# FFN weight binarisation, units 8 to 31: the sign tile, its buffer and the waits on ACT, PE and DVE

A Trainium2 kernel in raw Bass, reviewed for correctness before it was run.

## The reference

~~~python
import numpy as np
import jax
import jax.numpy as jnp
def _softmax(x, axis=-1):
    return jax.nn.softmax(x, axis=axis)
def _gelu(x):
    return jax.nn.gelu(x, approximate=True)
def _silu(x):
    return jax.nn.silu(x)
def _sigmoid(x):
    return jax.nn.sigmoid(x)
def _layernorm(x, axis=-1, eps=1e-05):
    m = jnp.mean(x, axis=axis, keepdims=True)
    v = jnp.var(x, axis=axis, keepdims=True)
    return (x - m) / jnp.sqrt(v + eps)
def _scatter_add(tgt, idx, src, axis=0):
    return tgt.at[idx].add(src)
def _segment_sum(src, seg, n):
    return jax.ops.segment_sum(src, seg, n)
kernel_name = 'mk_decoder_preln_d1_seqx_r4_1e4f9d'
def setup_inputs(seed: int=0):
    np.random.seed(seed)
    _w = jnp.asarray
    def _rec_inputs():
        import jax
        import jax.numpy as jnp
        _rk = jax.random.key(seed)
        x = -0.000125 + 0.9999 * jax.random.normal(jax.random.fold_in(_rk, 1), (2, 512, 1024), jnp.float32)
        _lenS = 512 - jax.random.randint(jax.random.fold_in(_rk, 7), (2,), 0, max(1, 512 // 4) + 1, jnp.int32)
        _lenS2 = 1024 - jax.random.randint(jax.random.fold_in(_rk, 8), (2,), 0, max(1, 1024 // 4) + 1, jnp.int32)
        _ctx_4096P = jax.random.normal(jax.random.fold_in(_rk, 11), (2, 16, 1024), jnp.float32)
        _ctx_4096c = jax.random.dirichlet(jax.random.fold_in(_rk, 511), 0.3 * jnp.ones((16,), jnp.float32), (2, 1024))
        _ctx_4096t = jnp.einsum('bsk,bkd->bsd', _ctx_4096c, _ctx_4096P)
        _ctx_4096t = _ctx_4096t * jax.lax.rsqrt(jnp.mean(jnp.square(_ctx_4096t)) + 1e-12) * 0.953939
        ctx_4096 = -5.72187e-05 + 0.999849 * (_ctx_4096t + 0.3 * jax.random.normal(jax.random.fold_in(_rk, 611), (2, 1024, 1024), jnp.float32))
        return (x, ctx_4096)
    x, ctx_4096 = _rec_inputs()
    def _L0_attn_setup():
        import jax, jax.numpy as jnp
        import numpy as np
        HIDDEN = 1024
        NH = 32
        NKV = 8
        HD = 128
        GS = 128
        BASE = 10000.0
        B, S = (2, 512)
        def _dequant(codes, scales):
            w = codes.astype(jnp.float32) - 8.0
            return w * jnp.repeat(scales, GS, axis=0)
        def _rope(x):
            s, d = (x.shape[2], x.shape[3])
            pos = jnp.arange(s, dtype=jnp.float32)
            inv_freq = 1.0 / BASE ** (jnp.arange(0, d, 2, dtype=jnp.float32) / d)
            f = pos[:, None] * inv_freq[None, :]
            cos = jnp.cos(f)[None, None]
            sin = jnp.sin(f)[None, None]
            xe = x[..., ::2]
            xo = x[..., 1::2]
            re = xe * cos - xo * sin
            ro = xo * cos + xe * sin
            return jnp.stack([re, ro], axis=-1).reshape(x.shape)
        key = jax.random.key(seed)
        ks = jax.random.split(key, 9)
        def codes(k, i, o):
            return jax.random.randint(k, (i, o), 0, 16, dtype=jnp.int32)
        def scales(k, i, o):
            return jax.random.uniform(k, (i // GS, o), dtype=jnp.float32) * 0.02
        return {'hidden_states': jax.random.normal(ks[0], (B, S, HIDDEN), jnp.float32), 'q_codes': codes(ks[1], HIDDEN, NH * HD), 'q_scales': scales(ks[2], HIDDEN, NH * HD), 'k_codes': codes(ks[3], HIDDEN, NKV * HD), 'k_scales': scales(ks[4], HIDDEN, NKV * HD), 'v_codes': codes(ks[5], HIDDEN, NKV * HD), 'v_scales': scales(ks[6], HIDDEN, NKV * HD), 'o_codes': codes(ks[7], NH * HD, HIDDEN), 'o_scales': scales(ks[8], NH * HD, HIDDEN)}
    _L0_attn_all = _L0_attn_setup()
    _L0_attn_in = {k: v for k, v in _L0_attn_all.items() if k in ('q_codes', 'q_scales', 'k_codes', 'k_scales', 'v_codes', 'v_scales', 'o_codes', 'o_scales')}
    del _L0_attn_all
    def _L0_xattn_setup():
        import jax, jax.numpy as jnp
        import numpy as np
        QMIN = 0.0
        QMAX = 255.0
        def fake_quant(x, scale, zp):
            s = scale.reshape(())
            z = zp.reshape(())
            q = jnp.clip(jnp.round(x / s + z), QMIN, QMAX)
            return (q - z) * s
        key = jax.random.key(seed)
        k1, k2 = jax.random.split(key)
        B, M, K, N = (4, 512, 1024, 1024)
        x1 = jax.random.normal(k1, (B, M, K), dtype=jnp.float32)
        x2 = jax.random.normal(k2, (B, K, N), dtype=jnp.float32)
        x1_scale = jnp.full((1,), 8.0 / 255.0, dtype=jnp.float32)
        x1_zp = jnp.full((1,), 128.0, dtype=jnp.float32)
        x2_scale = jnp.full((1,), 8.0 / 255.0, dtype=jnp.float32)
        x2_zp = jnp.full((1,), 128.0, dtype=jnp.float32)
        return {'x1': x1, 'x2': x2, 'x1_scale': x1_scale, 'x1_zp': x1_zp, 'x2_scale': x2_scale, 'x2_zp': x2_zp}
    _L0_xattn_all = _L0_xattn_setup()
    _L0_xattn_in = {k: v for k, v in _L0_xattn_all.items() if k in ('x1_scale', 'x1_zp', 'x2_scale', 'x2_zp')}
    del _L0_xattn_all
    def _L0_ffn_setup():
        import jax, jax.numpy as jnp
        import numpy as np
        IN_CHN = 1024
        OUT_CHN = 1024
        def binarize_weights(weight):
            scale = jax.lax.stop_gradient(jnp.mean(jnp.abs(weight), axis=1, keepdims=True))
            bin_no_grad = scale * jnp.sign(weight)
            clipped = jnp.clip(weight, -1.0, 1.0)
            return jax.lax.stop_gradient(bin_no_grad) - jax.lax.stop_gradient(clipped) + clipped
        key = jax.random.key(seed)
        kx, kw = jax.random.split(key)
        x = jax.random.normal(kx, (4, 512, IN_CHN), dtype=jnp.float32)
        weight = jax.random.uniform(kw, (OUT_CHN, IN_CHN), dtype=jnp.float32) * 0.001
        return {'x': x, 'weight': weight}
    _L0_ffn_all = _L0_ffn_setup()
    _L0_ffn_in = {k: v for k, v in _L0_ffn_all.items() if k in ('weight',)}
    del _L0_ffn_all
    return {'x': x, 'ctx_4096': ctx_4096, 'L0_attn_q_codes': _L0_attn_in['q_codes'], 'L0_attn_q_scales': _L0_attn_in['q_scales'], 'L0_attn_k_codes': _L0_attn_in['k_codes'], 'L0_attn_k_scales': _L0_attn_in['k_scales'], 'L0_attn_v_codes': _L0_attn_in['v_codes'], 'L0_attn_v_scales': _L0_attn_in['v_scales'], 'L0_attn_o_codes': _L0_attn_in['o_codes'], 'L0_attn_o_scales': _L0_attn_in['o_scales'], 'L0_xattn_x1_scale': _L0_xattn_in['x1_scale'], 'L0_xattn_x1_zp': _L0_xattn_in['x1_zp'], 'L0_xattn_x2_scale': _L0_xattn_in['x2_scale'], 'L0_xattn_x2_zp': _L0_xattn_in['x2_zp'], 'L0_ffn_weight': _L0_ffn_in['weight']}
def reference(x, ctx_4096, L0_attn_q_codes, L0_attn_q_scales, L0_attn_k_codes, L0_attn_k_scales, L0_attn_v_codes, L0_attn_v_scales, L0_attn_o_codes, L0_attn_o_scales, L0_xattn_x1_scale, L0_xattn_x1_zp, L0_xattn_x2_scale, L0_xattn_x2_zp, L0_ffn_weight):
    import jax
    import jax.numpy as jnp
    def _L0_attn_ref(hidden_states, q_codes, q_scales, k_codes, k_scales, v_codes, v_scales, o_codes, o_scales):
        import jax, jax.numpy as jnp
        import numpy as np
        HIDDEN = 1024
        NH = 32
        NKV = 8
        HD = 128
        GS = 128
        BASE = 10000.0
        B, S = (2, 512)
        def _dequant(codes, scales):
            w = codes.astype(jnp.float32) - 8.0
            return w * jnp.repeat(scales, GS, axis=0)
        def _rope(x):
            s, d = (x.shape[2], x.shape[3])
            pos = jnp.arange(s, dtype=jnp.float32)
            inv_freq = 1.0 / BASE ** (jnp.arange(0, d, 2, dtype=jnp.float32) / d)
            f = pos[:, None] * inv_freq[None, :]
            cos = jnp.cos(f)[None, None]
            sin = jnp.sin(f)[None, None]
            xe = x[..., ::2]
            xo = x[..., 1::2]
            re = xe * cos - xo * sin
            ro = xo * cos + xe * sin
            return jnp.stack([re, ro], axis=-1).reshape(x.shape)
        b, s, _ = hidden_states.shape
        q = hidden_states @ _dequant(q_codes, q_scales)
        k = hidden_states @ _dequant(k_codes, k_scales)
        v = hidden_states @ _dequant(v_codes, v_scales)
        q = q.reshape(b, s, NH, HD).transpose(0, 2, 1, 3)
        k = k.reshape(b, s, NKV, HD).transpose(0, 2, 1, 3)
        v = v.reshape(b, s, NKV, HD).transpose(0, 2, 1, 3)
        q = _rope(q)
        k = _rope(k)
        rf = NH // NKV
        k = jnp.repeat(k, rf, axis=1)
        v = jnp.repeat(v, rf, axis=1)
        scale = HD ** (-0.5)
        causal = jnp.tril(jnp.ones((s, s), dtype=bool))
        mask = jnp.where(causal, 0.0, -jnp.inf).astype(q.dtype)
        scores = jnp.einsum('bhqd,bhkd->bhqk', q, k) * scale + mask[None, None]
        attn = jax.nn.softmax(scores, axis=-1)
        out = jnp.einsum('bhqk,bhkd->bhqd', attn, v)
        out = out.transpose(0, 2, 1, 3).reshape(b, s, NH * HD)
        return out @ _dequant(o_codes, o_scales)
    def _L0_xattn_ref(x1, x2, x1_scale, x1_zp, x2_scale, x2_zp):
        import jax, jax.numpy as jnp
        import numpy as np
        QMIN = 0.0
        QMAX = 255.0
        def fake_quant(x, scale, zp):
            s = scale.reshape(())
            z = zp.reshape(())
            q = jnp.clip(jnp.round(x / s + z), QMIN, QMAX)
            return (q - z) * s
        q1 = fake_quant(x1, x1_scale, x1_zp)
        q2 = fake_quant(x2, x2_scale, x2_zp)
        return jnp.matmul(q1, q2)
    def _L0_ffn_ref(x, weight):
        import jax, jax.numpy as jnp
        import numpy as np
        IN_CHN = 1024
        OUT_CHN = 1024
        def binarize_weights(weight):
            scale = jax.lax.stop_gradient(jnp.mean(jnp.abs(weight), axis=1, keepdims=True))
            bin_no_grad = scale * jnp.sign(weight)
            clipped = jnp.clip(weight, -1.0, 1.0)
            return jax.lax.stop_gradient(bin_no_grad) - jax.lax.stop_gradient(clipped) + clipped
        bw = binarize_weights(weight)
        return jnp.einsum('bsi,oi->bso', x, bw)
    x = x + _L0_attn_ref(_layernorm(x, axis=-1), L0_attn_q_codes, L0_attn_q_scales, L0_attn_k_codes, L0_attn_k_scales, L0_attn_v_codes, L0_attn_v_scales, L0_attn_o_codes, L0_attn_o_scales)
    x = x + _L0_xattn_ref(_layernorm(x, axis=-1), ctx_4096, L0_xattn_x1_scale, L0_xattn_x1_zp, L0_xattn_x2_scale, L0_xattn_x2_zp)
    x = x + _L0_ffn_ref(_layernorm(x, axis=-1), L0_ffn_weight)
    return x
_drawn_inputs = setup_inputs
def setup_inputs(seed=0):
    import zlib
    import numpy as np
    out = dict(_drawn_inputs(seed))
    spreads = {}
    factors = {}
    for name, (base, spread) in spreads.items():
        noise = np.random.default_rng([zlib.crc32(name.encode()), seed]).standard_normal(out[name].shape)
        drawn = base * np.exp(spread * noise) if base else spread * noise
        out[name] = jnp.asarray(drawn.astype(out[name].dtype))
    for name, factor in factors.items():
        out[name] = (out[name] * factor).astype(out[name].dtype)
    return out
~~~

## The kernel before

This version passed the check below.

Parts that the change does not touch are left out, as marked.

~~~python
from contextlib import ExitStack
import numpy as np
import concourse.bass as bass
from concourse import mybir
ALU = mybir.AluOpType
ACT = mybir.ActivationFunctionType
AX_X = mybir.AxisListType.X
F32 = mybir.dt.float32
F16 = mybir.dt.float16
BF16 = mybir.dt.bfloat16
I32 = mybir.dt.int32
U8 = mybir.dt.uint8
P = 128
B, S, D = 2, 512, 1024
NH, NKV, HD, GS = 32, 8, 128, 128
RF = NH // NKV
TT = B * S // P
TB = S // P
KB = D // P
CTX = 1024
NB = D // S
EPS = 1e-5
LN_AT_ONCE = 4
CODE_ZERO = 8.0
SOFT_SCALE = float(HD) ** -0.5
MASKED = -1e30
MAX_FROM = 3e38
QMAX = 255.0
Q_MID = 128.0
TINY = 2.0 ** -60
H_UP = 2.0 ** 10
W_UP = 2.0 ** 12
K_UP = W_UP / 4
Q_UP = W_UP * SOFT_SCALE * 4
P_UP = 2.0 ** 15
O_UP = 2.0 ** 6
F_UP = 2.0 ** 14
PIECE = 512
CHUNK = 8 * PIECE
KV_STREAM = 4 * 8
SLOTS = B * RF
N_SLOTS = NKV * SLOTS
FIRST_PIECES = 2 * B
N_CUT = NH * B
STREAM_FIRST = KV_STREAM + FIRST_PIECES
NEXT_FROM = SLOTS // 2
Q_AHEAD = 2
N_EXACT = 3
RATIO_STEPS = 3 * N_EXACT + 1
EXACT = N_EXACT * P
Q_LEAD = 3
K_TILES = B * NKV
V_TILES = 2 * TT
K_RING = 4
K_BY_ACT = 2
K_BY_DVE = KB - K_BY_ACT
V_ORDER = [0, 1, 2, 3, 8, 9, 10, 11, 4, 5, 6, 7, 12, 13, 14, 15]
V_ALONE = 8
V_STAGES = 8
K_STAGES = 4
V_HERE = V_TILES - 2
BESIDE = [("V", n) for n in range(V_ALONE, V_HERE)] + [("Q", b) for b in range(B)]
PAIRS = K_TILES
Q_TURN_AT = {PAIRS - 3: 0, PAIRS - 1: 1}
Q_SUM_AT = PAIRS - 2
# ... lines 66 to 70 left out
K_LEAD = 3
K_ORDER = ([(h, 0) for h in range(K_LEAD)] + [(0, 1), (1, 1)]
           + [t for h in range(K_LEAD, NKV) for t in ((h, 0), (h - 1, 1))] + [(NKV - 1, 1)])
K_PLACE = [0, 4, 1, 5, 2, 6, 3, 7]
K_AHEAD = 12
K_CUT_AHEAD = K_AHEAD // 2 - 1
Q_CUT_AT = {5 + 2 * n: n for n in range(FIRST_PIECES)}
ABS_FROM = 3
ABS_AT = {x: (2 * (x - ABS_FROM), 2 * (x - ABS_FROM) + 1) for x in range(ABS_FROM, ABS_FROM + KB)}
TABLE_AT = 3
RATIO_FROM = 4
CB = D // P
UNITS = CB // B
O_LAG = 3
V_SLOTS = [(0, 2, 3, 5, 7), (7, 7, 8, 10, 12), (12, 12, 15, 16, 16)]
O_BACK = UNITS * O_LAG
N_UNITS = NH * CB
RING = 2
H3_BY_PE = 1
I1_BY_PE = 3
ADD_PARTS = 4
WF_PAIRS = KB // 2
WF_UNITS = WF_PAIRS * KB
WF_W = 2 * P
WF_FROM = (NKV - WF_PAIRS + 1) * SLOTS
def wf_late(p):
    if p < KB:
        return p
    return p - WF_FROM + KB - 1 if p > WF_FROM else None
def wf_early(p):
    if p < KB:
        return p + 1 if p + 1 < KB else None
    return p - WF_FROM + KB if p >= WF_FROM else None
def wf_loads(p):
    if p == 0:
        return [1, 2]
    if p < KB:
        return [p + 2]
    u = p - WF_FROM + KB + 1
    return [u] if p > WF_FROM and u < WF_UNITS else []
TWO_FROM = N_UNITS - CB
LATE_UNITS = range(3, UNITS)
# ... lines 113 to 128 left out
SCALE_ROW = KV_STREAM
O_ROWS = [(0, 8, 1, 4), (4, 12, 2, 56), (60, 124, 1, 4)]
CTX_GROUPS = B * KB // 4
SCORE_UNITS = [[(3, 0)], [(2, 0), (0, 384)], [(1, 0)]]
SCORE_AT = {0: 0, 1: 128, 2: 384, 3: 768}
SCORE_COL = {3: 0, 2: 1, 0: 2, 1: 3}
PROB_W = 1280
TURN_STEP = 3
TURN_BLOCKS = 3 * TURN_STEP + TB
TURN_W = TURN_BLOCKS * P
TURN_PARTS = [(2, 3), (0, 1)]
TURN_RUNS = [[(2, 4)], [(0, 1), (1, 2)]]
TURNED = 16 * 2 * len(TURN_PARTS)
def build(nc, x_in, ctx_in, codes, scales, q_scales, q_scalars, ffn_w, rope_cos, rope_sin, ident_in, mask_in, out):
    with ExitStack() as ctx:
        def sb(name, shape, dt):
            return ctx.enter_context(nc.sbuf_tensor(name, shape, dt))
        def psum(name):
            return ctx.enter_context(nc.psum_tensor(name, [P, 2, 512], F32))
        def sem(name):
            return ctx.enter_context(nc.semaphore(name))
# ... lines 150 to 180 left out
        sums = sb("sums", [P, 8], F32)
        wf_mean = sb("wf_mean", [P, 2, KB], F32)
        def words(t, pattern, rows):
            return t.rearrange(pattern).bitcast(F32).rearrange("p (r n) -> p r n", r=rows)
# ... lines 185 to 195 left out
        wf_words = w_b[:, 0, CHUNK // 2:CHUNK].bitcast(F32)
        wf_halves = w_b[:, 0, CHUNK - 2 * WF_W:CHUNK].rearrange("p (l n) -> p l n", l=2)
        prob16 = w_b[:, 1, 0:2 * TURN_W].rearrange("p (l n) -> p l n", l=2)
        i1 = w_b[:, 1, 0:2 * D].bitcast(BF16).rearrange("p (r n) -> p r n", r=2)
# ... lines 200 to 221 left out
            r = m % V_STAGES
            return v_flat[:, NKV // 2 + r // 2, r % 2 * B * S:(r % 2 + 1) * B * S].bitcast(F32)
        def v_piece(m, l):
            return v_weights[m // 8][:, l, m % 8 * PIECE:(m % 8 + 1) * PIECE]
        def k_codes(head, kb, n=P):
            at = K_PLACE[head] % 4 * KB * P + kb * P
            return w_a[:, K_PLACE[head] // 4, at:at + n]
        def k_sum_of(m, j):
            return prob[:, j * S:(j + 1) * S] if m % 2 == 0 else x_acc[:, 5, j * S:(j + 1) * S]
        def h_half(t, l):
            return x_acc[:, t, :].bitcast(F16)[:, l * D:(l + 1) * D]
        def k_part(m, l):
            head, b = K_ORDER[m]
            return k_sb[:, head, l, b * S:(b + 1) * S]
        def q_rot(p):
            return work[:, p, 0:S] if known(p) and p < Q_AHEAD else rot[:, :]
        def q_swap_of(p):
            return work[:, p, S:2 * S] if known(p) and p < Q_AHEAD else swapped[:, :]
        late_swap, late_rot = (x_acc[:, 7, j * S:(j + 1) * S] for j in range(2))
        def k_scale_of(m, kb):
            n = 2 * K_ORDER[m][0] + kb // 4
            return k_scale[:, kb % 4, n:n + 1]
        def v_part(n, l):
            i = V_ORDER[n]
            return v_sb[:, i // TT * RF:(i // TT + 1) * RF, l, i % TT, :]
        def bw_pair(q, l):
            if q == 0:
                return w_a[:, l, CHUNK // 2:CHUNK].rearrange("p (j n) -> p j n", j=2)
            return (k_sb[:, :, :, :], v_sb[:, :, :, :, :].rearrange("p h j t d -> p h j (t d)"))[l][
                :, NKV - WF_PAIRS - 1 + q, :, :]
        def wf_place(u):
            if u == 0:
                return ctx_raw[:, 0:WF_W], ctx_raw[:, WF_W:2 * WF_W]
            return wf_words[:, u % 2 * WF_W:(u % 2 + 1) * WF_W], wf_words[:, 2 * WF_W:3 * WF_W]
        def i2_tile(m):
            return i2_place[(m // 2) % 2][:, m // 4, m % 2, :]
        def x1_rows(t, h=None):
            c0, c1 = (0, CB) if h is None else (h * UNITS, (h + 1) * UNITS)
            return x_acc[:, c0:c1, t * P:(t + 1) * P]
        def by_block(row):
            return row.rearrange("p (k t) -> p k t", t=P)
        proj_ps, out_ps, score_ps, side_ps = psum("proj_ps"), psum("out_ps"), psum("score_ps"), psum("side_ps")
        o_banks = [proj_ps, out_ps]
        q_ps, pv_ps = side_ps[:, 0, :], side_ps[:, 1, :]
        def h_bank(t):
            return (side_ps, score_ps)[t % 2]
        def v_bank(n):
            return (out_ps if n in (2, 3) else side_ps if n in (6, 7) else proj_ps)[:, n % 2, :]
        def k_bank(n):
            return (out_ps, score_ps)[n % K_RING // 2][:, n % 2, :]
        def q_bank(p):
            if isinstance(p, int) and p < FIRST_PIECES:
                return (q_ps, pv_ps, q_ps, out_ps[:, 1, :])[p]
            return q_ps
        def late_unit(k):
            return (stage_s[:, :, :], stage_o[:, :, :].bitcast(F32))[k % 2]
        def col_ps(b, h):
            return [q_ps, score_ps[:, 0, :], score_ps[:, 1, :], q_ps][b * NB + h]
        x_landed = [sem(f"x_landed{t}") for t in range(TT)]
        const_landed = sem("const_landed")
        rope_landed = sem("rope_landed")
# ... lines 283 to 346 left out
        ao_hi = sem("ao_hi")
        ao_ready = sem("ao_ready")
        o_done = sem("o_done")
        o_added = sem("o_added")
# ... lines 351 to 367 left out
        wf_clipped = sem("wf_clipped")
        wf_signed = sem("wf_signed")
        wf_diff = sem("wf_diff")
        wf_added = sem("wf_added")
        wf_hi = sem("wf_hi")
# ... lines 373 to 416 left out
        def each_group(eng, body):
# ... lines 418 to 420 left out
            for g in range(CTX_GROUPS + 1, NKV):
                body(g)
        end_var, end_tmp = pv_ps[:, 0:LN_AT_ONCE], pv_ps[:, LN_AT_ONCE:2 * LN_AT_ONCE]
        def x1_codes(t):
            return xn[t % 2][:, 0:D // 4].bitcast(U8)
# ... lines 426 to 431 left out
        def _(sp):
# ... lines 433 to 514 left out
            def load_wf(u):
                q, t = divmod(u, KB)
                if u >= 3:
                    sp.wait_ge(wf_added, u - 1)
                sp.dma_start(wf_place(u)[0], wf_rows[t][:, q * WF_W:(q + 1) * WF_W]).then_inc(wf_landed[u % 2], 16)
            def turn_wf(u):
                q, t = divmod(u, KB)
# ... lines 522 to 527 left out
            def body(g, with_ctx=False):
                for i in range(SLOTS):
# ... lines 530 to 539 left out
                    if known(p) and p == N_SLOTS - 1:
                        sp.wait_ge(q_done, N_SLOTS)
                        load_xs(0)
                        load_xs(1)
# ... lines 544 to 576 left out
        def _(pe):
# ... lines 578 to 602 left out
            def v_group(n, kb):
                c, j = divmod(V_ORDER[n], TT)
                pe.wait_ge(v_cut, 8 * c + kb + 1)
                if kb == 0:
# ... lines 607 to 610 left out
                    if n == 2:
                        pe.wait_ge(k_scale_ready, 1)
                    elif n in (4, 5, 8, 9):
                        pe.wait_ge(v_ready, n - 3)
                    elif n >= 10:
                        pe.wait_ge(v_ready, n - 1)
                mm = three_products(v_bank(n), lambda l: hT[:, l, kb, j * P:(j + 1) * P],
# ... lines 618 to 635 left out
            def turn_scales():
                pe.wait_ge(scale_rows_landed, 32)
                pe.wait_ge(h_ready, 2 * TB)
                for c in range(UNITS):
                    mm = pe.transpose(pv_ps[:, c * P:(c + 1) * P], scale_rows[:, c * P:(c + 1) * P], ident[:, :])
                mm.then_inc(rows_turned, 1)
            def q_exact(g, i, e):
# ... lines 643 to 657 left out
            def q_part(g, i, kbs):
# ... lines 659 to 661 left out
                if known(p) and p < Q_AHEAD and kbs[0] % 4 == 0:
                    pe.wait_ge(piece_done, kbs[0] // 4 + 1)
                elif kbs[0] == first:
                    pe.wait_ge(piece_done, g * SLOTS + (2 * h + 2))
                if kbs[0] == first:
                    if known(p) and p == 0:
                        pe.wait_ge(h_ready, 2 * TB)
                    elif known(p) and p == 1:
                        pe.wait_ge(o_table_ready, 1)
                    elif known(p) and p < FIRST_PIECES:
                        pe.wait_ge(q_summed, 1)
                    else:
# ... lines 674 to 713 left out
                            q_part(0, n, range(f % KB, f % KB + 1))
            def v_blocks(a, z):
                for n in range(a, z):
                    v_group(V_HERE + n // KB, n % KB)
            def scores(p, i, g, u, part=slice(None)):
                b, r = i % B, score_bank(i, u)
                if u == 0:
                    if known(p) and p == 0:
                        pe.wait_ge(k_ready, K_ORDER.index((0, 1)) + 1)
                        pe.wait_ge(k_first, K_TILES * K_BY_ACT)
                        pe.wait_ge(k_rest, K_TILES * K_BY_DVE)
                    if known(p) and p == SLOTS - 1:
                        pe.wait_ge(k_ready, K_TILES)
                    pe.wait_ge(q_ready, p + 1)
                units = SCORE_UNITS[u][part]
                if units[0] == SCORE_UNITS[u][0] and not (known(p) and 3 * p + u < 2):
                    pe.wait_ge(exp_done, p * 3 + (u - 1))
                for qb, off in units:
                    w = (qb + 1) * P
                    o = score_ps[:, r, off:off + w]
                    q = [q_sb[:, l, qb * P:(qb + 1) * P] for l in range(2)]
                    k = [k_sb[:, bass.ds(g, 1), l, b * S:b * S + w].rearrange("p a t -> p (a t)") for l in range(2)]
                    pe.matmul(o, q[0], k[0], start=True, stop=False)
                    pe.matmul(o, q[0], k[1], start=False, stop=False)
                    mm = pe.matmul(o, q[1], k[0], start=False, stop=True)
                if units[-1] == SCORE_UNITS[u][-1]:
                    mm.then_inc(s_done[u], 1)
            def weigh(p, i, g):
                b = i % B
                pe.wait_ge(prob_turned, p * TURNED + TURNED)
                if known(p) and p == 0:
                    pe.wait_ge(v_ready, V_HERE)
                else:
                    pe.wait_ge(ao_ready, p)
                order = [(0, 0, 0), (0, 0, 1)] + [(kb, l, m) for kb in range(1, TB) for l, m in ((0, 0), (0, 1), (1, 0))]
                for kb, l, m in order + [(0, 1, 0)]:
                    at = kb + kb * TURN_STEP
                    mm = pe.matmul(pv_ps[:, kb * P:S],
                                   v_sb[:, bass.ds(g, 1), l, b * TB + kb, :].rearrange("p a d -> p (a d)"),
                                   probT[:, m, at:kb + (TB - 1) * TURN_STEP + 1:TURN_STEP, :],
                                   start=(kb, l, m) == (0, 0, 0), stop=(kb, l, m) == (0, 1, 0))
                mm.then_inc(pv_done, 1)
            def o_unit(p, i, k):
                h, cb = unit_of(i, k)
                o = o_banks[k % 2]
                if k == 0:
                    pe.wait_ge(o_codes_done, p - 2)
                    if cb == 0:
                        pe.wait_ge(ao_ready, p - 1)
                if known(p) and p == O_LAG and k < 2:
                    pe.wait_ge(*((v_ready, V_TILES), (q_summed, FIRST_PIECES))[k])
                else:
                    pe.wait_ge(o_added, p * UNITS + (k - O_BACK - 1))
                for b in range(B):
                    for l in range(2):
                        mm = pe.matmul(o[:, b, :], o_codes[:, h % RING, cb * P:(cb + 1) * P],
                                       ao[:, h % 2, l, b * S:(b + 1) * S], start=l == 0, stop=l == 1)
                mm.then_inc(o_done, 1)
            def slot(g, i):
                p = g * SLOTS + i
                prev = (g, i - 1) if i else (g - 1, SLOTS - 1)
                ahead = (g, i + Q_AHEAD) if i < SLOTS - Q_AHEAD else (g + 1, i + Q_AHEAD - SLOTS)
                has_prev = not (known(p) and p == 0)
                has_ahead = not (known(p) and p >= N_SLOTS - Q_AHEAD)
                has_o = not (known(p) and p < O_LAG)
                if known(p) and p == N_SLOTS - 1:
                    scores(p, i, g, 0)
                    o_unit(p - 1, prev[1], 3)
# ... lines 782 to 788 left out
                    weigh(p - 1, prev[1], prev[0])
                    o_unit(N_SLOTS, 0, 0)
                    o_unit(N_SLOTS, 0, 1)
                    return
                v_at = V_SLOTS[p] if known(p) and p < O_LAG else None
# ... lines 794 to 801 left out
                if known(p) and p == O_LAG:
                    o_unit(p, i, 0)
                elif has_o:
                    o_unit(p - 1, prev[1], 3)
                scores(p, i, g, 1, slice(0, 1))
# ... lines 807 to 830 left out
            def two_units(b, k):
                n = TWO_FROM + b * UNITS + k
                if b == 0 and k % 2 == 0:
                    pe.wait_ge(o_codes_done, N_SLOTS - 1 + k // 2)
                if k == 0:
                    pe.wait_ge(ao_ready, (NH - 1) * B + b + 1)
                if b and k < 2:
                    pe.wait_ge(y_copied, k + 2)
# ... lines 839 to 846 left out
            def column_sums(b, h, ks=range(KB)):
# ... lines 848 to 850 left out
                if ks[0] == 0:
                    pe.wait_ge(*[(q_summed, N_SLOTS), (exp_done, 3 * N_SLOTS - 1), (exp_done, 3 * N_SLOTS), (cc_ready, 1)]
                               [b * NB + h])
                for k in ks:
# ... lines 855 to 977 left out
        def _(act):
# ... lines 979 to 1042 left out
            def q_swap(p):
                act.wait_ge(q_done, p + 1)
                if known(p) and p == Q_AHEAD:
                    act.wait_ge(k_summed, K_TILES - 1)
                elif not (known(p) and p < Q_AHEAD):
                    act.wait_ge(q_summed, p)
                if by_parts(p):
# ... lines 1050 to 1076 left out
            def last_scales():
                act.wait_ge(o_added, (N_SLOTS - 1) * UNITS - O_BACK)
                act.activation(o_now[:, (NH - 1) % 2, :], o_table[:, NH - 1, :], ACT.Copy).then_inc(o_now_ready, 1)
            def exps(p, i, u):
# ... lines 1081 to 1101 left out
                free = (q_done, p + (RING - i % B))
                piece(p + FIRST_PIECES, i % 2, q_region(i), Q_UP, free, (EXACT, 0)[i % B])
            def prob_split(p, part):
                act.wait_ge(norm_done, p * 2 + (part + 1))
                if part == 0 and not (known(p) and p == 0):
                    act.wait_ge(prob_turned, p * TURNED)
                for at, to, w in prob_runs(part):
                    ins = act.activation(prob16[:, 0, to:to + w], prob[:, at:at + w], ACT.Copy)
                ins.then_inc(prob_hi[part], 1)
            def ao_part(p, i):
                h, b = divmod(i, B)
                act.wait_ge(pv_done, p + 1)
                if not (known(p) and p < 2 * B):
                    act.wait_ge(o_done, p * UNITS + (-UNITS * b - CB))
                act.activation(ao[:, h % 2, 0, b * S:(b + 1) * S], pv_ps, ACT.Copy, scale=O_UP / P_UP)\
                    .then_inc(ao_hi, 1)
            def abs_load(a):
                t, h = divmod(a, 2)
                if a == 0:
                    act.wait_ge(h_landed[0], 32)
                act.dma_start(abs_in[h], wf_rows[t][:, h * S:(h + 1) * S]).then_inc(abs_landed[h], 16)
            def abs_part(a):
                t, h = divmod(a, 2)
                act.wait_ge(abs_landed[h], 16 * t + 16)
                act.activation(abs_in[h], abs_in[h], ACT.Abs, scale=1.0 / D,
                               accum_out=wf_mean[:, h, t:t + 1]).then_inc(abs_done, 1)
                act.wait_ge(abs_done, a + 1)
                if a + 2 < 2 * KB:
                    abs_load(a + 2)
            def wf_sign(u):
                raw, diff = wf_place(u)
                act.wait_ge(wf_clipped, u + 1)
                if u >= 2:
                    act.wait_ge(wf_split, u)
                act.activation(diff, raw, ACT.Sign).then_inc(wf_signed, 1)
            def wf_upper(u):
                act.wait_ge(wf_added, u + 1)
                if u >= 1:
                    act.wait_ge(wf_turned, 2 * 16 * u)
                act.activation(wf_halves[:, 0, :], wf_place(u)[1], ACT.Copy, scale=F_UP).then_inc(wf_hi, 1)
            def slot(g, i, with_ctx=False):
                p = g * SLOTS + i
                has_prev = not (known(p) and p == 0)
                has_next = not (known(p) and p >= N_SLOTS - 1)
                has_ahead = not (known(p) and p >= N_SLOTS - Q_AHEAD)
                has_piece = not (known(p) and p + FIRST_PIECES >= N_CUT)
                next_q = (g, i + Q_AHEAD) if i < SLOTS - Q_AHEAD else (g + 1, i + Q_AHEAD - SLOTS)
                if i % B and not (known(p) and p < O_LAG):
                    o_scales(g, i)
                if with_ctx:
                    q, _ = ctx_half(g, i)
                    tile = ctx_rows[bass.ds((g - 1) * 4 + i // 2, 1), :, (i % 2) * S:(i % 2 + 1) * S]
                    act.wait_ge(ctx_free, q + 1)
                    act.dma_start(ctx_raw[:, :], tile.rearrange("a p n -> (a p) n")).then_inc(ctx_landed, 16)
                if has_ahead and by_parts(p + Q_AHEAD):
                    q_base(*next_q, 0)
                if has_ahead and by_parts(p + Q_AHEAD):
                    q_base(*next_q, 1)
                exps(p, i, 0)
                if has_ahead and by_parts(p + Q_AHEAD):
                    q_base(*next_q, 2)
                o_cut(p, i)
                if has_next and not by_parts(p + 1):
                    q_hi(p + 1)
                exps(p, i, 1)
                if has_next and by_parts(p + 1):
                    q_hi(p + 1)
                if known(p) and wf_late(p) is not None:
                    wf_upper(wf_late(p))
                if known(p) and p == N_SLOTS - 1:
                    last_scales()
                exps(p, i, 2)
# ... lines 1174 to 1183 left out
                if known(p) and 0 < p < O_LAG:
                    v_evict(V_HERE + p - 1)
                if known(p) and wf_early(p) is not None:
                    wf_sign(wf_early(p))
                if has_ahead and by_parts(p + Q_AHEAD):
                    q_copy(p + Q_AHEAD)
                elif has_ahead:
                    q_swap(p + Q_AHEAD)
                if has_prev and known(p) and p < O_LAG:
# ... lines 1193 to 1196 left out
                prob_split(p, 1)
                if known(p) and p == N_SLOTS - 1:
                    column_part(0, 0)
                if not (known(p) and p < O_LAG):
# ... lines 1201 to 1259 left out
            for x in range(PAIRS):
# ... lines 1261 to 1283 left out
                if x == ABS_FROM + KB - 1:
                    act.dma_start(wf_place(0)[0], wf_rows[0][:, 0:WF_W]).then_inc(wf_first_landed, 16)
            act.preload_act_table(ACT.Exp)
            k_upper(PAIRS - 2)
# ... lines 1288 to 1302 left out
            def x1_sum(t):
                act.wait_ge(x1_scaled, t + 1)
                if t == 0:
                    act.wait_ge(prob_turned, TURNED * N_SLOTS)
                if t >= 2 + I1_BY_PE:
                    act.wait_ge(i1_by_dma[t % 2], 16 * ((t - 2 - I1_BY_PE) // 2 + 1))
# ... lines 1309 to 1323 left out
            def i1_T_part(t):
                act.wait_ge(i1_turned, t + 1)
                if t == 0:
                    act.wait_ge(pv_done, N_SLOTS)
                act.activation(i1_T[:, t % 2, :, :].rearrange("p k t -> p (k t)"),
                               q_ps.bitcast(BF16), ACT.Copy).then_inc(i1T_ready, 1)
# ... lines 1330 to 1381 left out
        def _(pool):
# ... lines 1383 to 1399 left out
            def q_lo(p):
                pool.wait_ge(q_hi_done, p + 1)
                pool.tensor_tensor(q_sb[:, 1, :], q_rot(p), q_sb[:, 0, :], ALU.subtract).then_inc(q_ready, 1)
            def k_convert(m):
                pool.wait_ge(k_landed[m % K_STAGES], 16 * (m // K_STAGES + 1))
                pool.tensor_scalar(k_codes(m // 2, m % 2 * 4, PIECE), k_codes_in(m), -CODE_ZERO, 1.0,
                                   ALU.add, ALU.mult).then_inc(k_cut, 1)
            def v_lower(m):
                pool.wait_ge(v_hi, m + 1)
                pool.tensor_tensor(v_piece(m, 1), v_scaled_in(m), v_piece(m, 0), ALU.subtract).then_inc(v_cut, 1)
            def k_join(m):
                pool.wait_ge(k_rest, (m + 1) * K_BY_DVE)
# ... lines 1412 to 1417 left out
            def k_lower(m):
                pool.wait_ge(k_hi, m + 1)
                pool.tensor_tensor(k_part(m, 1), rot[:, :], k_part(m, 0), ALU.subtract).then_inc(k_ready, 1)
            pool.wait_ge(const_landed, 16 * 2)
            pool.tensor_copy(ident_b[:, :], ident[:, :]).then_inc(const_ready, 1)
            pool.memset(mask_b[:, 0:S - P], 0.0)
            pool.tensor_copy(mask_b[:, S - P:S], swapped[:, 0:P]).then_inc(const_ready, 1)
            def h_lower(t):
                pool.wait_ge(h_upped, t - TB + 1)
                pool.tensor_tensor(h_half(t, 1), hn[:, t % TB, :], h_half(t, 0), ALU.subtract).then_inc(h_lowered, 1)
            for m in range(16):
                v_lower(m)
# ... lines 1430 to 1440 left out
            def wf_clip(u):
                raw, _ = wf_place(u)
                pool.wait_ge(*((wf_landed[u % 2], 16 * ((u + 1) // 2)) if u else (wf_first_landed, 16)))
                pool.tensor_scalar(raw, raw, 1.0, -1.0, ALU.min, ALU.max).then_inc(wf_clipped, 1)
            for x in range(PAIRS):
                if x:
# ... lines 1447 to 1462 left out
            def wf_add(u):
                raw, diff = wf_place(u)
                pool.wait_ge(wf_diff, u + 1)
                pool.tensor_tensor(diff, diff, raw, ALU.add).then_inc(wf_added, 1)
            wf_add(0)
            def body(g, with_ctx=False):
# ... lines 1469 to 1521 left out
        def _(dve):
# ... lines 1523 to 1553 left out
            def piece_lo(n, r, region, up, exact=0):
                w, col = region
                dve.wait_ge(piece_hi, n + 1)
                dve.scalar_tensor_tensor(w[:, 1, col + exact:col + PIECE], stage_s[:, r, exact:PIECE], up,
                                         w[:, 0, col + exact:col + PIECE], ALU.mult, ALU.subtract).then_inc(piece_done, 1)
            def v_scale(m):
                dve.wait_ge(v_up, m + 1)
# ... lines 1561 to 1588 left out
            def late_lower():
                m = K_TILES - 1
                dve.wait_ge(k_hi, K_TILES)
                dve.tensor_tensor(k_part(m, 1), late_rot, k_part(m, 0), ALU.subtract).then_inc(k_ready, 1)
            def v_rest(i):
                dve.wait_ge(v_hi_done, i + 1)
                dve.scalar_tensor_tensor(v_part(i, 1), v_bank(i).rearrange("p (h d) -> p h d", h=RF),
                                         1.0 / (H_UP * W_UP), v_part(i, 0), ALU.mult, ALU.subtract).then_inc(v_ready, 1)
            def h_stats(t):
                dve.wait_ge(x_landed[t], 16)
# ... lines 1599 to 1604 left out
            def h_split(t, us=range(2)):
                for u in us:
                    dve.wait_ge(h_hi, 2 * t + u + 1)
                    dve.scalar_tensor_tensor(hT[:, 1, 4 * u:4 * u + 4, t * P:(t + 1) * P],
                                             h_bank(t)[:, u, :].rearrange("p (k t) -> p k t", k=4), H_UP,
                                             hT[:, 0, 4 * u:4 * u + 4, t * P:(t + 1) * P],
                                             ALU.mult, ALU.subtract).then_inc(h_ready, 1)
            def k_scales():
                dve.wait_ge(rows_turned, 1)
# ... lines 1614 to 1677 left out
            def q_sum(p):
                dve.wait_ge(q_sined, p + 1)
                dve.wait_ge(q_cosed, p + 1)
                if known(p) and p == Q_AHEAD:
                    dve.wait_ge(k_ready, K_TILES - 1)
                elif not (known(p) and p < Q_AHEAD):
                    dve.wait_ge(q_ready, p)
                dve.tensor_tensor(q_rot(p), rot[:, :] if by_parts(p) else q_bank(p), q_swap_of(p), ALU.add)\
                    .then_inc(q_summed, 1)
            def scale_table():
                dve.wait_ge(rows_turned, 2)
                turned = pv_ps.rearrange("p (c r) -> p r c", c=UNITS)
                for s0, row, step, n in O_ROWS:
                    ins = dve.tensor_scalar(
# ... lines 1692 to 1695 left out
            def ratio_step(k):
                rows = q_scale_rows.rearrange("p (h k) -> p h k", k=KB)
                by, of = q_ratio[:, :, :], rows[:, :, 1:N_EXACT]
                per = stats.rearrange("p c h n -> p (c h n)")[:, 0:NH]
                if k:
                    dve.wait_ge(q_ratio_step, k)
                else:
                    dve.wait_ge(scale_rows_landed, 32)
                e = (k - 3) // 3
                if k == 0:
                    ins = dve.tensor_tensor(by, of, of, ALU.mult)
                elif k == 1:
                    ins = dve.tensor_scalar(by, by, TINY * TINY, 2 * TINY, ALU.is_lt, ALU.mult)
                elif k == 2:
                    ins = dve.tensor_tensor(by, by, of, ALU.add)
                elif k < RATIO_STEPS - 1 and k % 3 == 0:
                    ins = dve.reciprocal(per, by[:, :, e])
                elif k < RATIO_STEPS - 1 and k % 3 == 1:
                    ins = dve.tensor_tensor(per, by[:, :, e - 1] if e else rows[:, :, 0], per, ALU.mult)
                else:
                    row, up = (per, 1.0) if k < RATIO_STEPS - 1 else (by[:, :, N_EXACT - 2], Q_UP)
                    c = CB + e
                    dve.tensor_scalar(o_table[:, 0:NH - Q_LEAD, c], row[:, Q_LEAD:NH], up, None, ALU.mult)
                    dve.tensor_scalar(o_table[:, NH - Q_LEAD:NH, c], row[:, NH - Q_LEAD:NH], up, None, ALU.mult)
                    ins = dve.tensor_scalar(o_now[:, 1, c:c + 1], row[:, Q_LEAD - 1:Q_LEAD], up, None, ALU.mult)
                ins.then_inc(q_ratio_step, 1)
            def wf_difference(u):
                raw, diff = wf_place(u)
                if u == 0:
                    dve.wait_ge(mean_ready, 1)
                dve.wait_ge(wf_signed, u + 1)
                dve.scalar_tensor_tensor(diff, diff, wf_mean[:, 0, u % KB:u % KB + 1], raw, ALU.mult, ALU.subtract)\
                    .then_inc(wf_diff, 1)
            def wf_lower(u):
                dve.wait_ge(wf_hi, u + 1)
                dve.scalar_tensor_tensor(wf_halves[:, 1, :], wf_place(u)[1], F_UP, wf_halves[:, 0, :],
                                         ALU.mult, ALU.subtract).then_inc(wf_split, 1)
            for x in range(PAIRS):
                m = x
                k_add(m, 2, 3)
                for n in v_over(x):
                    v_rest(n)
                k_add(m, 4)
                if x in Q_CUT_AT:
                    piece_scale(Q_CUT_AT[x], Q_CUT_AT[x] % 2)
                k_add(m, 5)
                if x in Q_CUT_AT:
                    piece_lo(Q_CUT_AT[x], Q_CUT_AT[x] % 2, q_region(Q_CUT_AT[x]), Q_UP)
                k_add(m, 6, 7)
                if x:
                    k_sum(m - 1)
                if x == Q_SUM_AT:
                    q_sum(0)
                if x in Q_TURN_AT:
                    q_cos(Q_TURN_AT[x])
                if x == TABLE_AT:
                    scale_table()
                if RATIO_FROM <= x < RATIO_FROM + RATIO_STEPS:
                    ratio_step(x - RATIO_FROM)
            dve.wait_ge(abs_done, 2 * KB)
            dve.tensor_tensor(wf_mean[:, 0, :], wf_mean[:, 0, :], wf_mean[:, 1, :], ALU.add).then_inc(mean_ready, 1)
            def maxima(p, i, u):
                dve.wait_ge(const_ready, 2)
# ... lines 1759 to 1783 left out
            def ao_rest(p, i):
                h, b = divmod(i, B)
                dve.wait_ge(ao_hi, p + 1)
                dve.scalar_tensor_tensor(ao[:, h % 2, 1, b * S:(b + 1) * S], pv_ps, O_UP / P_UP,
                                         ao[:, h % 2, 0, b * S:(b + 1) * S], ALU.mult, ALU.subtract)\
                    .then_inc(ao_ready, 1)
            def slot(g, i, with_ctx):
                p = g * SLOTS + i
                has_prev = not (known(p) and p == 0)
                has_next = not (known(p) and p >= N_SLOTS - 1)
                has_ahead = not (known(p) and p >= N_SLOTS - Q_AHEAD)
                has_o = not (known(p) and p < O_LAG)
                has_piece = not (known(p) and p + FIRST_PIECES >= N_CUT)
                n = p + FIRST_PIECES
                p_ge2 = not (known(p) and p < 2)
                if known(p) and p == N_SLOTS - 1:
                    maxima(p, i, 0)
                    ao_rest(p - 2, i - 2)
# ... lines 1802 to 1811 left out
                    o_add(p, i, 1)
                    wf_difference(wf_early(p))
                    o_add(p, i, 2)
                    o_add(p, i, 3)
                    ao_rest(p - 1, i - 1)
                    for k in range(UNITS):
                        o_add(N_SLOTS, 0, k)
                    dve.wait_ge(o_now_ready, NH)
                    return
# ... lines 1821 to 1852 left out
                if with_ctx:
                    q, dst = ctx_half(g, i)
                    dve.wait_ge(ctx_scaled, q + 1)
                    dve.tensor_scalar(dst, ctx_codes, Q_MID, None, ALU.subtract).then_inc(ctx_free, 1)
                if known(p) and wf_late(p) is not None:
                    wf_lower(wf_late(p))
                if has_piece:
                    piece_lo(n, i % 2, q_region(i), Q_UP, (EXACT, 0)[i % B])
                if known(p) and wf_early(p) is not None:
                    wf_difference(wf_early(p))
                if known(p) and 0 < p < 3:
                    (late_sum, late_lower)[p - 1]()
# ... lines 1865 to 1902 left out
            def h3_lo(t):
                for u in range(2):
                    dve.wait_ge(h3_hi, 2 * t + u + 1)
                    dve.scalar_tensor_tensor(h3_T[:, t % 2, 1, 4 * u:4 * u + 4, :],
                                             out_ps[:, u, :].rearrange("p (k t) -> p k t", k=4), H_UP,
                                             h3_T[:, t % 2, 0, 4 * u:4 * u + 4, :],
                                             ALU.mult, ALU.subtract).then_inc(h3_split, 1)
            def h3_low(t):
                dve.wait_ge(h3_upper, 2 * (t - H3_BY_PE) + 2)
                if t > H3_BY_PE:
                    dve.wait_ge(h3_low_turned[(t - 1) % 2], 16 * ((t - 1 - H3_BY_PE) // 2 + 1))
                dve.scalar_tensor_tensor(h3_halves[:, 1, :], h3[t % 2], H_UP, h3_halves[:, 0, :],
                                         ALU.mult, ALU.subtract).then_inc(h3_lower, 1)
            def y_part(t, h):
                dve.wait_ge(ffn_done, 2 * t + h + 1)
# ... lines 1918 to 1925 left out
            row_roots(1, x1_stats(0, 0), 0, lambda: ao_rest(N_SLOTS - 1, SLOTS - 1))
            dve.wait_ge(prob_lo[1], N_SLOTS)
            x1_norm(0, 0)
            add_two(1, 0)
# ... lines 1930 to 1993 left out
def kernel(**inputs):
# ... lines 1995 to 2017 left out
    args = [nc.dram_tensor(k, v.shape, mybir.dt.from_np(v.dtype), kind="ExternalInput").ap()
            for k, v in arrays.items()]
    out = nc.dram_tensor("out_0_dram", (B, S, D), F32, kind="ExternalOutput").ap()
# ... lines 2021 to 2024 left out
~~~

## The change

The binarised FFN weight is prepared in 256-column units hidden under the attention slots, and all units after the first share one SBUF tile, `diff`, for sign, difference and sum. From unit 8 on, the change writes the sign into the first half of the attention-output PSUM bank `pv_ps`, which is idle between the evacuation of one slot and the weighted sum of the next. The ScalarE `Sign` then no longer waits for the previous unit's `wf_lower` to finish with `diff`. New waits on `ao_ready` and `wf_diff` reserve the bank for the sign during that window.

~~~diff
--- before.py
+++ after.py
@@ -248,8 +248,10 @@
             if q == 0:
                 return w_a[:, l, CHUNK // 2:CHUNK].rearrange("p (j n) -> p j n", j=2)
             return (k_sb[:, :, :, :], v_sb[:, :, :, :, :].rearrange("p h j t d -> p h j (t d)"))[l][
                 :, NKV - WF_PAIRS - 1 + q, :, :]
+        def wf_sign_place(u):
+            return pv_ps[:, 0:WF_W] if u >= KB else wf_place(u)[1]
         def wf_place(u):
             if u == 0:
                 return ctx_raw[:, 0:WF_W], ctx_raw[:, WF_W:2 * WF_W]
             return wf_words[:, u % 2 * WF_W:(u % 2 + 1) * WF_W], wf_words[:, 2 * WF_W:3 * WF_W]
@@ -740,8 +742,10 @@
                     mm.then_inc(s_done[u], 1)
             def weigh(p, i, g):
                 b = i % B
                 pe.wait_ge(prob_turned, p * TURNED + TURNED)
+                if known(p) and WF_FROM <= p + 1 < N_SLOTS:
+                    pe.wait_ge(wf_diff, wf_early(p + 1) + 1)
                 if known(p) and p == 0:
                     pe.wait_ge(v_ready, V_HERE)
                 else:
                     pe.wait_ge(ao_ready, p)
@@ -1128,13 +1132,14 @@
                 act.wait_ge(abs_done, a + 1)
                 if a + 2 < 2 * KB:
                     abs_load(a + 2)
             def wf_sign(u):
-                raw, diff = wf_place(u)
                 act.wait_ge(wf_clipped, u + 1)
-                if u >= 2:
+                if u >= KB:
+                    act.wait_ge(ao_ready, WF_FROM + u - KB - 1)
+                elif u >= 2:
                     act.wait_ge(wf_split, u)
-                act.activation(diff, raw, ACT.Sign).then_inc(wf_signed, 1)
+                act.activation(wf_sign_place(u), wf_place(u)[0], ACT.Sign).then_inc(wf_signed, 1)
             def wf_upper(u):
                 act.wait_ge(wf_added, u + 1)
                 if u >= 1:
                     act.wait_ge(wf_turned, 2 * 16 * u)
@@ -1723,9 +1728,10 @@
                 raw, diff = wf_place(u)
                 if u == 0:
                     dve.wait_ge(mean_ready, 1)
                 dve.wait_ge(wf_signed, u + 1)
-                dve.scalar_tensor_tensor(diff, diff, wf_mean[:, 0, u % KB:u % KB + 1], raw, ALU.mult, ALU.subtract)\
+                dve.scalar_tensor_tensor(diff, wf_sign_place(u), wf_mean[:, 0, u % KB:u % KB + 1], raw,
+                                         ALU.mult, ALU.subtract)\
                     .then_inc(wf_diff, 1)
             def wf_lower(u):
                 dve.wait_ge(wf_hi, u + 1)
                 dve.scalar_tensor_tensor(wf_halves[:, 1, :], wf_place(u)[1], F_UP, wf_halves[:, 0, :],
~~~

## The check

The check is the build for the chip, then a run in the instruction-level simulator with its race detector on. The run must end, and the outputs must be finite and agree with the reference within bounds. The ways it can end:

A. it passes
B. a data race: two accesses to the same memory (SBUF, PSUM or DRAM) that nothing orders, a PSUM bank conflict among them
C. a semaphore race: a wait that different increments can meet, or an increment or clear that is not ordered with a wait and can change what the wait sees
D. deadlock or hang: instructions wait on each other for ever, whether the build finds the cycle, the simulator stops, or the run times out
E. NaN or inf turns up in an output or on the way
F. wrong values: finite, but they differ from the reference by more than the check allows
G. a read of memory that was never written or still holds another tile's data, or an access out of bounds
H. the build refuses the kernel: no space, an operand or instruction that the hardware rules do not allow, or a check of the builder such as low-precision accumulation
I. the chip stops the program with an error

## The review, before the run

**Numbers.** `WF_FROM` is 40, `KB` is 8 and `N_SLOTS` is 64. `wf_early(p)` is p-32 for p = 40..63, which gives units 8..31. `wf_late(p)` is p-33 from p = 41. Groups 5 to 7 are unrolled, so `known(p)` holds for all of these slots.

**pv_ps, the riskiest buffer.** Its writers are `weigh` on PE and now `wf_sign` on ACT. Its readers are `ao_part` on ACT, `ao_rest` on DVE and now `wf_difference` on DVE.
- In slot p, `act.wait_ge(ao_ready, WF_FROM + u - KB - 1)` with u = p-32 asks for p-1. That count means `ao_rest(p-2)` is done, and behind it `ao_part(p-2)` and `weigh(p-2)`.
- DVE then reads after `wait_ge(wf_signed, u + 1)`.
- PE slot p runs `weigh(p-1)`. Its new wait is `wf_early(p) + 1`, so it writes only after that read.
- Low edge, p = 40: the sign waits for 39, and `weigh(39)` waits for `wf_diff` 9.
- High edge, p = 63: the sign waits for 62, and `weigh(62)` waits for 32, the last unit.
- `weigh(63)` needs no wait, because no sign is written to the bank between `weigh(62)` and it.
- `q_ps` is the other bank of `side_ps`. The other visible uses of `pv_ps` are the setup and `end_var`, both outside slots 40..63.

**diff in SBUF.** The first writer for u >= 8 is now `wf_difference(u)`, and the old `wf_split` wait is gone.
- The previous unit's readers and writers after `wf_difference(u-1)` are `wf_add(u-1)`, `wf_upper(u-1)` and `wf_lower(u-1)`.
- `wf_lower(u-1)` waits for `wf_hi`, which follows `wf_added`, and it precedes `wf_difference(u)` in DVE program order.
- What remains is a write after a read on one in-order engine. The Trainium skill's VectorE page describes the unsafe same-engine case as a read after a write, which this is not.
- In the last slot `wf_lower(30)` is not visible. The old `wf_split` wait would have hung had it come after `wf_difference(31)`, so it must be earlier.

**raw.** Its reuse is still guarded by `sp.wait_ge(wf_added, u - 1)`. Sign and difference both come before the add.

**Deadlock, the place of least trust.** There are two new edges: `ao_rest(p-2)` to sign(p), and `wf_difference(p)` to `weigh(p-1)`.
- In the last slot DVE runs `maxima(p, i, 0)`, `ao_rest(p - 2, i - 2)`, then `o_add(p, i, 1)` and the difference, and `ao_rest(p - 1, i - 1)` only later. The first edge therefore points forward.
- ACT's `ao_part(61)` must precede `exps(63, 1)`. That exp needs `maxima(63, 1)`, which follows `ao_rest(61)` on DVE.
- On PE `weigh(62)` has only `o_unit(N_SLOTS, ...)` after it, so slot 63's scores and o-units come before it.
- `o_unit(63, 3)` would need `o_added` 242, which `o_add(p, i, 1)` supplies before the difference.
- In slots 40..62 part of the PE and DVE order is left out. A cycle would need `weigh(p-1)` ahead of `scores(p, i, g, 2)` or of `o_unit(p, i, 1)`, or `ao_rest(p-2)` behind the difference. The last slot argues against both. A late `weigh` also fits its wait on the transposes of slot p-1.

**Semaphores.** In the visible code `ao_ready` and `wf_diff` each count on DVE only, with absolute values. The new waits never ask for more than is produced: 62 of 64 and 32 of 32.

**Hardware rules.**
- ACT writes fp32 to PSUM.
- The DVE instruction has one PSUM tensor input, `raw` in SBUF and an SBUF pointer scalar. The skill's PSUM page allows one PSUM tensor input.
- Pool still touches only `diff` and `raw` in SBUF.
- `weigh` starts with a full-width `start=True` matmul, so the sign data cannot leak into its sum. By the same PSUM page, engine writes leave the written-bits alone.

**Uninitialised reads and numerics.** All 256 sign columns are written before they are read. The values are the same fp32 signs as before, and units 0..7 keep the old path. `wf_sign_place` names `pv_ps` before its assignment, but the closure resolves it at call time.

Chances: A 74%, B 8%, C 2%, D 12%, E 0.5%, F 1.5%, G 1%, H 1%, I 0%.

Forecast: A

## The result

The version failed with a data race.

~~~text
RaceCondition: Single-core race (core 0)
WRITE(w_b) without proper synchronization with prior op READ(w_b) which is DVE instruction #1049, but this WRITE is only synchronized with DVE instructions through #1047.
Prior Instruction I-12966 : DVE TensorScalarPtr wait:S[wf_hi]>=9 out=[dt.float16@w_b_set+3840:[[8192, 128], [1, 256]]] in=[dt.float32@w_b_set+1536:[[4096, 128], [1, 256]], 16384, dt.float16@w_b_set+3584:[[8192, 128], [1, 256]]] op0=AluOpType.mult reverse0=False op1=AluOpType.subtract reverse1=False apply_transpose=False is_tensor_scalar_addr=False is_scalar_tensor_tensor=True is_tensor_tensor_scan=False negate_second_output=False  update:S[wf_split]++1
Current Instruction I-12970 : DVE TensorScalarPtr wait:S[wf_signed]>=10 out=[dt.float32@w_b_set+1536:[[4096, 128], [1, 256]]] in=[dt.float32@side_ps_set+512:[[1024, 128], [1, 256]], dt.float32@wf_mean_set+1:[[16, 128], [1, 1]], dt.float32@w_b_set+1280:[[4096, 128], [1, 256]]] op0=AluOpType.mult reverse0=False op1=AluOpType.subtract reverse1=False apply_transpose=False is_tensor_scalar_addr=False is_scalar_tensor_tensor=True is_tensor_tensor_scan=False negate_second_output=False  update:S[wf_diff]++1
~~~

## The repair

A later version passed the same check. Against the failing version:

~~~diff
--- before.py
+++ after.py
@@ -1723,18 +1723,20 @@
                     dve.tensor_scalar(o_table[:, 0:NH - Q_LEAD, c], row[:, Q_LEAD:NH], up, None, ALU.mult)
                     dve.tensor_scalar(o_table[:, NH - Q_LEAD:NH, c], row[:, NH - Q_LEAD:NH], up, None, ALU.mult)
                     ins = dve.tensor_scalar(o_now[:, 1, c:c + 1], row[:, Q_LEAD - 1:Q_LEAD], up, None, ALU.mult)
                 ins.then_inc(q_ratio_step, 1)
             def wf_difference(u):
                 raw, diff = wf_place(u)
                 if u == 0:
                     dve.wait_ge(mean_ready, 1)
                 dve.wait_ge(wf_signed, u + 1)
+                if u >= KB:
+                    dve.wait_ge(wf_split, u)
                 dve.scalar_tensor_tensor(diff, wf_sign_place(u), wf_mean[:, 0, u % KB:u % KB + 1], raw,
                                          ALU.mult, ALU.subtract)\
                     .then_inc(wf_diff, 1)
             def wf_lower(u):
                 dve.wait_ge(wf_hi, u + 1)
                 dve.scalar_tensor_tensor(wf_halves[:, 1, :], wf_place(u)[1], F_UP, wf_halves[:, 0, :],
                                          ALU.mult, ALU.subtract).then_inc(wf_split, 1)
             for x in range(PAIRS):
                 m = x
~~~

## Why

The fault is a lost ordering edge on the shared SBUF tile `diff`, which for every unit after 0 is `wf_words[:, 2 * WF_W:3 * WF_W]`.

**Identifying the pair.**
- The tool's prior instruction waits for `S[wf_hi]>=9`, so it is `wf_lower(8)`. It reads `w_b_set+1536`. That is 1024 words into the row for `wf_words`, plus `2 * WF_W` = 512, which is `diff`.
- The current instruction waits for `S[wf_signed]>=10`, so it is `wf_difference(9)`. It reads the sign from `side_ps_set+512`, which is `pv_ps`, and writes `w_b_set+1536`, the same `diff`.
- Both run in slot 41: `wf_late(41)` = 41 - 40 + 7 = 8 and `wf_early(41)` = 41 - 40 + 8 = 9.

The DVE slot code traces `wf_lower(wf_late(p))`, then `piece_lo`, since 41 + 4 is below `N_CUT` = 64, and then `wf_difference(wf_early(p))`. The read of `diff` therefore precedes the write in program order, but no wait proves that the read has finished.

**What ordered them before.** `wf_sign(u)` itself wrote `diff`, after `act.wait_ge(wf_split, u)`. `wf_split` rises once per `wf_lower`, so a count of u means `wf_lower(u-1)` has completed. DVE then waited for `wf_signed`, and through ACT this proved that its own earlier read was over. One wait on ACT protected two writes of `diff`: the sign directly, and the difference through it.

**What the change did.** The sign moved to `pv_ps`, so for u >= 8 the wait became `act.wait_ge(ao_ready, WF_FROM + u - KB - 1)`. That is right for the new buffer and, after unit 8, says nothing about `wf_lower(u-1)`. The first overwrite of `diff` is now the `scalar_tensor_tensor` in `wf_difference`, whose only wait in these units is `dve.wait_ge(wf_signed, u + 1)`.

For unit 9 the waits reach back only to DVE instruction #1047, and `wf_lower(8)` is #1049. Which instruction #1047 is, and through which semaphore it was proved, the message does not say.

**Why unit 9 comes first.** For unit 8 the previous reader is `wf_lower(7)` in slot 7. The sign of unit 8 waits for `ao_ready` 39, a DVE count from far later than slot 7. In slots 41 to 62 the reader and the writer stand in the same slot. Units 10 to 30 repeat the pattern in the visible lines. For unit 31 the place of `wf_lower(30)` is not visible. The message reports one pair, so none of these later units is shown.

**The repair.** It adds one guarded wait to `wf_difference`: `if u >= KB:` followed by `dve.wait_ge(wf_split, u)`. It puts the dropped condition in front of the instruction that now needs it, and ACT can still issue the sign early. The guard fits, because units 2 to 7 keep the ACT wait and unit 1 follows unit 0, whose `diff` lies in `ctx_raw`. The wait cannot block for ever in the visible slots, since `wf_lower(u-1)` stands earlier on the same engine.

Nothing else changed and the later version passed. So the `pv_ps` waits, the new wait in `weigh` and the PSUM operand were not the fault. The wait supplies a real completion order and does not hide the accesses. Whether the unordered write could ever overtake the read in hardware is not settled.

## On a chip

No harm on a chip is shown: the pair is a write after a read on one in-order engine, and in slot 41 `piece_lo` stands between them, though in slots 60 to 62 `has_piece` is false and the visible lines put nothing between them. The Trainium skill's VectorE page measures stale data for a read directly after a write on that engine, and reports that one intervening instruction or a semaphore removes it. It neither measures nor clears the write-after-read case, so the only shown objection is the simulator's race detector.

## The review in hindsight

The review found the exact pair and then dismissed it: "What remains is a write after a read on one in-order engine. The Trainium skill's VectorE page describes the unsafe same-engine case as a read after a write, which this is not." It took the absence of a measured hazard for proof of order. The check asks whether a wait proves the earlier access complete, and no line was quoted that does so for `wf_lower(u-1)`.

The code pointed the other way. `ratio_step` has DVE wait on its own `q_ratio_step` before every step after the first, so there this kernel does not rely on issue order alone, though most of those steps read what an earlier step wrote. The dropped `act.wait_ge(wf_split, u)` was also the only visible wait tying `wf_lower(u-1)` to the next write of `diff`. Asking what else that wait protected would have turned "the old `wf_split` wait is gone" into a race.

The conclusions on the `pv_ps` edges, the counts, deadlock and the operand rules held: the repaired version leaves all of them as they were and passes. The review named deadlock as the place of least trust, while the fault lay in `diff`.

## What to carry to other kernels

When a write moves to another buffer and its wait changes with it, list every later write of the old buffer that relied on that wait through a chain of semaphores. Check that the next writer of the old buffer has that wait itself or another proof that the earlier accesses are complete. Two compute instructions on VectorE that touch the same bytes, at least one of them writing, need a proof of completion under the race detector, a write after a read included; program order did not satisfy it here. The version that waits on the reader's own semaphore, on the same engine, passed the check.
